# A change to a kernel

A Trainium2 kernel in raw Bass. Each change is traced through the code before it is run; then its result is given, and at the end why.

## The inputs

From the reference program:

~~~python
kernel_name = 'mk_dlrm_tower_d1_rec_r8_3e0854'
~~~

The reference program's inputs, by name, type and shape:

~~~text
dense_ctx: float32 [2048, 16]
ids: int32 [2048, 27]
tbl_0: float32 [1250, 128]
tbl_1: float32 [12500, 128]
tbl_2: float32 [125000, 128]
tbl_3: float32 [1250, 128]
tbl_4: float32 [1000, 128]
tbl_5: float32 [1250, 128]
tbl_6: float32 [12500, 128]
tbl_7: float32 [12500, 128]
tbl_8: float32 [12500, 128]
tbl_9: float32 [1250, 128]
tbl_10: float32 [1250, 128]
tbl_11: float32 [1250, 128]
tbl_12: float32 [1000, 128]
tbl_13: float32 [12500, 128]
tbl_14: float32 [12500, 128]
tbl_15: float32 [1250, 128]
tbl_16: float32 [1000, 128]
tbl_17: float32 [1250, 128]
tbl_18: float32 [12500, 128]
tbl_19: float32 [1000, 128]
tbl_20: float32 [12500, 128]
tbl_21: float32 [1250, 128]
tbl_22: float32 [1000, 128]
tbl_23: float32 [1250, 128]
tbl_24: float32 [1250, 128]
tbl_25: float32 [1000, 128]
tbl_26: float32 [1250, 128]
W_top1: float32 [367, 512]
b_top1: float32 [512]
W_top2: float32 [512, 256]
b_top2: float32 [256]
W_top3: float32 [256, 1]
~~~

## The kernel

This version passes the check below. Lines that stand in the diff are not repeated here, as marked.

~~~python
from contextlib import ExitStack
import concourse.bass as bass
from concourse import mybir
ALU = mybir.AluOpType
ACT = mybir.ActivationFunctionType
F32 = mybir.dt.float32
F32R = mybir.dt.float32r
F16 = mybir.dt.float16
I32 = mybir.dt.int32
P = 128
DMA = 16
# ... lines 12 to 25 stand in the diff
        for j in range(i + 1, F):
            pair[i, j] = len(pair)
    order = [pair[min(i, (i + s) % F), max(i, (i + s) % F)]
             for s in range(F // 2, 0, -1) for i in range(F - 1, -1, -1)]
    return order + list(range(len(pair), rows))
def dlrm_tower(nc, dense_ctx, ids, tables, W1, b1, W2, b2, W3, out):
    batch, F = ids.shape
    D = tables[0].shape[1]
    ND = dense_ctx.shape[1]
    H1, H2 = W1.shape[1], W2.shape[1]
    TILES = batch // P
    UT = 2
    UNITS = TILES // UT
    UB = UT * P
    GROUP = 4
    QP = P // GROUP
    PAIRS = F * (F - 1) // 2
    K1 = -(-(PAIRS + ND) // P)
    C1, C2 = H1 // P, H2 // P
    assert D == P and F <= QP and PAIRS + ND == W1.shape[0] and TILES % UT == 0
    TG = [[f0 + step * n for n in range(count)] for f0, step, count in GATHERED]
    NT = len(TG)
    TH = NT // 2
    assert NT % 2 == 0 and sorted(sum(TG, []) + list(ONEHOT)) == list(range(F))
    slot_of = {f: n for n, f in enumerate(sum(TG, []))}
    NF = len(slot_of)
    NO = len(ONEHOT)
    VR = SPLIT_ROWS
    chunks = [tables[f].shape[0] // VR for f in ONEHOT]
    first_chunk = [sum(chunks[:n]) for n in range(NO)]
    CMAX = max(chunks)
    kinds = sorted(set(chunks))
    RP = NO // 2
    CH = CMAX // 2
    assert all(tables[f].shape[0] % (2 * VR) == 0 and tables[f].shape[0] < 2048 for f in ONEHOT)
# ... lines 61 to 67 stand in the diff
    DRAM_ROWS = F * (S + 2 * F)
    Z_START = F * F - S * F - (F - 1)
    z_parts = [(c, min(P, PAIRS - c * P)) for c in range(K1)]
    dense_row = PAIRS - (K1 - 1) * P
    assert 0 < dense_row and dense_row + ND <= P
# ... lines 73 to 85 stand in the diff
        def bank(name):
            return ctx.enter_context(nc.psum_tensor(name, [P, 4, P], F32))
        def sem(name):
# ... lines 89 to 95 stand in the diff
        W1_sb = [sb(f"W1_sb{n}", [P, K1, H1], F32R) for n in range(2)]
        W2_sb = [sb(f"W2_sb{n}", [P, C1, H2], F32R) for n in range(2)]
        W3_sb = [sb(f"W3_sb{n}", [P, C2], F32R) for n in range(2)]
        W3_raw = sb("W3_raw", [P, C2])
# ... lines 100 to 111 stand in the diff
        Gs_all = sb("Gs_all", [P, F, P])
        Gs = [Gs_all[P // UT * u:P // UT * u + F, :, :] for u in range(UT)]
# ... lines 114 to 119 stand in the diff
        W2_raw = whole[:, 0:C1 * H2].rearrange("p (c n) -> p c n", c=C1)
        Z = whole[:, 0:K1 * UB].rearrange("p (c b) -> p c b", c=K1)
        hidden = whole[:, K1 * UB:(K1 + 2) * UB].rearrange("p (n b) -> p n b", n=2)
        Zs = [sb(f"Zs{n}", [P, K1, UB], F32R) for n in range(2)]
        h1 = [sb(f"h1_{n}", [P, C1, UB], F32R) for n in range(2)]
# ... lines 125 to 132 stand in the diff
            return flat(b)[:, n * UB:(n + 1) * UB]
        ids_landed = sem("ids_landed")
        dense_landed = sem("dense_landed")
        bias_landed = sem("bias_landed")
        cleared = sem("cleared")
# ... lines 138 to 144 stand in the diff
        W_landed = [sem(f"W{n}_landed") for n in (1, 2, 3)]
        W_high = sem("W_high")
        W_low = sem("W_low")
        idx_ready = sem("idx_ready")
        gathered = [sem(f"gathered{q}") for q in range(NT)]
        slot_free = sem("slot_free")
        rows_t_done = sem("rows_t_done")
        rows_t_dve = sem("rows_t_dve")
        rows_t_act = sem("rows_t_act")
# ... lines 154 to 167 stand in the diff
        z_low = sem("z_low")
        m_done = sem("m_done")
        relu_done = sem("relu_done")
        relu_low = sem("relu_low")
        y_ready = sem("y_ready")
        out_landed = sem("out_landed")
        block = ctx.enter_context(nc.Block())
        def wait_since(eng, semaphore, count):
# ... lines 176 to 182 stand in the diff
        def quarter(n):
            table = n // 4 * 2 + n % 2
            count = chunks[table] // 2
            return table, n // 2 % 2 * count, count
        def weight_rows(c):
            return min(P, W1.shape[0] - c * P)
        @block.sync
        def _(sp):
            sp.dma_start(ids_sb[:], ids.rearrange("(p t) f -> p t f", t=TILES)).then_inc(ids_landed, DMA)
            def load_quarter(n):
                table, c0, count = quarter(n)
                if n >= RAW:
                    sp.wait_ge(low_ready, n - RAW + 1)
                sp.dma_start(raw[n % RAW][:, 0:count, :],
                             tables[ONEHOT[table]].rearrange("(p c) d -> p c d", p=VR)[:, c0:c0 + count, :])\
                  .then_inc(raw_landed[n % RAW], DMA)
            load_quarter(0)
            sp.dma_start(rows[:, :, QP:], dense_ctx.rearrange("(p t) f -> p t f", t=TILES)).then_inc(dense_landed, DMA)
            for n in range(1, RAW):
                load_quarter(n)
            with nc.allow_non_contiguous_dma("vectors, once"):
# ... lines 204 to 209 stand in the diff
            sp.wait_ge(rows_t_act, RG)
# ... lines 211 to 223 stand in the diff
                    dst = bass.AP(tensor=scratch.tensor, offset=scratch.offset + start * P,
                                  ap=[[(F - 1) * P, i1 - i0], [F * P, j1 - j0], [1, P]])
                    sp.dma_start(dst, Gs[u][i0:i1, F - j1:F - j0, :]).then_inc(rows_landed[u], DMA)
                if not first:
                    sp.wait_ge(z_low, i)
                sp.dma_start(Z[dense_row:dense_row + ND, K1 - 1, u * P:(u + 1) * P], denseT[:, bass.ts(t, 1), :])\
                  .then_inc(z_landed[u], DMA)
                sp.wait_ge(rows_landed[u], DMA * len(BLOCKS) * (i + 1))
                for c, n in z_parts:
                    start = Z_START + c * P
                    sp.dma_start(Z[0:n, c, u * P:(u + 1) * P], spread_rows[u][start:start + n, :])\
# ... lines 235 to 243 stand in the diff
        @block.gpsimd
        def _(pool):
            def gather_tile(i, u, first):
                t = UT * i + u
                pool.wait_ge(idx_ready, t + 1)
                pool.sem_inc(slot_free, 1)
                for q, group in enumerate(TG):
                    if not first:
                        pool.wait_ge(t_done, NT * (t - 1) + q + 1)
                        pool.sem_inc(slot_free, 1)
                    for f in group:
                        pool.indirect_dma_start(
                            E[:, slot_of[f], :], None, tables[f],
                            bass.IndirectOffsetOnAxis(ap=idx[:, u, f:f + 1], axis=0),
                        ).then_inc(gathered[q], DMA)
            pool.memset(ident[:], 0.0).then_inc(cleared, 1)
            pool.wait_ge(cleared, 1)
            pool.affine_select(out=ident[:], in_=ident[:], compare_op=ALU.not_equal, fill=1.0, base=0,
                               pattern=[[-1, P]], channel_multiplier=1).then_inc(ident_ready, 1)
            for n, c in enumerate(kinds):
                pool.iota(number[n][:], pattern=[[1, c]], base=0, channel_multiplier=c).then_inc(numbers_made, 1)
            gather_tile(0, 0, True)
            gather_tile(0, 1, False)
            with pool.Fori(1, UNITS) as i:
                for u in range(UT):
                    gather_tile(i, u, False)
        @block.tensor
        def _(pe):
            pe.wait_ge(ident_ready, 1)
            pe.wait_ge(rows_ready, 1)
            pe.wait_ge(dense_landed, DMA)
            for g in range(RG):
                for n in range(4):
                    last = pe.transpose(row_banks[g][0:QP + ND, n, :], rows[:, 4 * g + n, :], ident[:])
                last.then_inc(rows_t_done, 1)
            def T(i, u, q, first):
                t = UT * i + u
                pe.wait_ge(gathered[q], DMA * len(TG[q]) * (t + 1))
                if q >= 2 or not first:
                    pe.wait_ge(et_act if q % 2 else et_dve, TH * t + q // 2)
                else:
                    pe.wait_ge(rows_t_dve, RG)
                    pe.wait_ge(rows_t_act, RG)
# ... lines 287 to 298 stand in the diff
                pe.wait_ge(onehot_ready, n + 1)
                if first:
                    pe.wait_ge(low_ready, 2 * h + 2)
# ... lines 302 to 312 stand in the diff
                    for c in range(count):
                        chunk = first_chunk[table] + count * (h % 2) + c
                        for part in (high, low):
                            last = pe.matmul(half(banks[k], 0), part[:, chunk, :], onehot[h % 2][:, k, c, :],
# ... lines 317 to 324 stand in the diff
                    pe.wait_ge(et_dve, TH * t + TH)
# ... lines 326 to 333 stand in the diff
                    moving = ET[:, u, b:b + GROUP, 0:F]
                    last = pe.matmul(flat(psG[s % 2])[:, m * GROUP * F:(m + 1) * GROUP * F],
                                     stationary, moving, start=True, stop=True)
                last.then_inc(g_done, 1)
            def min_units(n):
                return min(n, UNITS) if isinstance(n, int) else n
            def products(out_, weights, values, begins, ends):
                for w, v in ((0, 0), (0, 1), (1, 0)):
# ... lines 342 to 387 stand in the diff
            unit(1)
            with pe.Fori(2, UNITS - 1) as i:
                unit(i)
            unit(UNITS - 1, last_unit=True)
            for s in range(NS):
# ... lines 393 to 399 stand in the diff
            [(W2_raw, W2_sb, lambda w: w[:, :, :])],
            [(W3_raw, W3_sb, lambda w: w[:, :])],
        ]
        def copy_et(eng, copy, i, u, q, first, done):
            t = UT * i + u
            f0, step, count = GATHERED[q]
            eng.wait_ge(t_done, NT * t + q + 1)
            if not first:
# ... lines 408 to 446 stand in the diff
                dve.wait_ge(high_ready, n + 1)
                dve.tensor_tensor(low[:, c0:c0 + count, :], raw[n % RAW][:, 0:count, :],
                                  high[:, c0:c0 + count, :].bitcast(F32), ALU.subtract).then_inc(low_ready, 1)
# ... lines 450 to 463 stand in the diff
                for raw_w, parts, shape in weight_parts[n]:
                    dve.wait_ge(W_high, n + 1)
                    last = dve.tensor_tensor(shape(parts[1]), shape(raw_w), shape(parts[0]).bitcast(F32), ALU.subtract)
                last.then_inc(W_low, 1)
            def split_z_low(i):
                dve.wait_ge(z_high, i + 1)
                for cs, n in z_pieces:
                    last = dve.tensor_tensor(Zs[1][0:n, cs, :], Z[0:n, cs, :], Zs[0][0:n, cs, :].bitcast(F32),
                                             ALU.subtract)
                last.then_inc(z_low, 1)
            def hidden_low(i, m):
                h, n = (h1, m) if m < C1 else (h2, m - C1)
                dve.wait_ge(relu_done, RELUS * i + m + 1)
                dve.tensor_tensor(h[1][:, n, :], hidden[:, m % 2, :], h[0][:, n, :].bitcast(F32), ALU.subtract)\
                   .then_inc(relu_low, 1)
            dve.wait_ge(numbers_made, len(kinds) + 1)
            for h in range(2):
                split_low(2 * h)
# ... lines 482 to 514 stand in the diff
                            write_y(i - 1)
                if first:
                    split_weights_low(1)
                    split_weights_low(2)
            def next_indices(i, u, last_unit):
                if not last_unit:
                    dve.wait_ge(t_done, NT * (UT * i + u) + NT)
                    dve.tensor_copy(idx[:, u:u + 1, :], ids_sb[:, bass.ts(UT * (i + 1) + u, 1), :])\
                       .then_inc(idx_ready, 1)
            def write_y(i):
                dve.wait_ge(m_done, MS * i + MS)
                dve.tensor_copy(y_sb[:, :, bass.ds(UT * i, UT)].rearrange("o p t -> o t p"),
                                half(psO[0], 0)[0:1, :].rearrange("o (t p) -> o t p", t=UT)).then_inc(y_ready, 1)
            unit(0, first=True)
            unit(1)
# ... lines 530 to 542 stand in the diff
            def split_high(n):
                table, c0, count = quarter(n)
                c0 += first_chunk[table]
                act.wait_ge(raw_landed[n % RAW], DMA * (n // RAW + 1))
                act.copy(high[:, c0:c0 + count, :], raw[n % RAW][:, 0:count, :]).then_inc(high_ready, 1)
            def copy_o(i, r, first):
                act.wait_ge(o_done, 2 * RP * i + 2 * r + 2)
                if not first:
                    act.wait_ge(g_done, NS * UT * i)
                for k in range(2):
# ... lines 553 to 571 stand in the diff
                    last = act.copy(shape(parts[0]), shape(raw_w))
                last.then_inc(W_high, 1)
            def split_z_high(i):
                for u in range(UT):
                    act.wait_ge(z_landed[u], ZD * i + ZD)
                wait_since(act, m_done, MS * (i - 1) + C1)
                for cs, n in z_pieces:
                    last = act.copy(Zs[0][0:n, cs, :], Z[0:n, cs, :])
                last.then_inc(z_high, 1)
            split_high(0)
            split_high(1)
# ... lines 583 to 617 stand in the diff
            split_weights_high(2)
            act.wait_ge(bias_landed, 2 * DMA)
            unit(1)
            with act.Fori(2, UNITS - 1) as i:
# ... lines 622 to 633 stand in the diff
    from concourse.bass_utils import run_bass_kernel_spmd
    nc = bacc.Bacc("TRN2", target_bir_lowering=False, num_devices=1)
    arrays, aps = {}, {}
    for name, value in inputs.items():
        if name == "W_top1":
            value = np.asarray(value)[weight_order(inputs["ids"].shape[1], value.shape[0])]
        arrays[f"in_{name}"] = np.ascontiguousarray(value)
        a = arrays[f"in_{name}"]
        aps[name] = nc.dram_tensor(f"in_{name}", a.shape, mybir.dt.from_np(a.dtype), kind="ExternalInput").ap()
    batch, features = inputs["ids"].shape
    out = nc.dram_tensor("y_out", (batch, 1), F32, kind="ExternalOutput").ap()
    dlrm_tower(nc, aps["dense_ctx"], aps["ids"], [aps[f"tbl_{f}"] for f in range(features)],
               aps["W_top1"], aps["b_top1"], aps["W_top2"], aps["b_top2"], aps["W_top3"], out)
    result = run_bass_kernel_spmd(nc, [arrays], core_ids=[0])
    return result.results[0]["y_out"]
~~~

## The check

Each version is built for the chip and then run in the instruction-level simulator with its race detector on. The run must end, and the outputs must be finite and agree with the reference within bounds. A version can fail by a data race, a semaphore race, a deadlock, NaN or inf, wrong values, a read of memory that it has not written, or a refusal by the build. The simulator fills memory that was never written with NaN and refuses most reads of bytes that still belong to an earlier tile.

## Change 1, to the kernel above

~~~diff
--- before.py
+++ after.py
@@ -12,14 +12,6 @@
 SPLIT_ROWS = 125
 ONEHOT = (4, 12, 16, 19, 22, 25, 24, 26)
 GATHERED = ((0, 1, 4), (5, 1, 4), (9, 1, 3), (13, 1, 3), (17, 3, 3), (18, 3, 2))
-def spread(few, many):
-    steps, taken = [], 0
-    for n, step in enumerate(few):
-        steps.append(step)
-        upto = len(many) * (n + 1) // len(few)
-        steps += many[taken:upto]
-        taken = upto
-    return steps
 def weight_order(F, rows):
     pair = {}
     for i in range(F):
@@ -61,7 +53,6 @@
     assert NO % 4 == 0 and all(chunks[2 * r] == chunks[2 * r + 1] for r in range(RP))
     SG = 4
     NS = P // GROUP // SG
-    VQ, AQ = (0,), (1, 2, 3)
     S = F // 2
     assert F % 2 and S * F == PAIRS
     BLOCKS = ((0, S + 1, 1, F, 0), (S + 1, F, S + 2, F, 0), (S + 1, F, 0, S, 1))
@@ -73,13 +64,18 @@
     ZD = DMA * (K1 + 1)
     MS = C1 + C2 + 1
     RELUS = C1 + C2
-    g_steps = [("G", s) for s in range(NS)]
-    o_steps = [("O", h) for h in range(2 * RP)]
-    t_steps = [("T", q) for q in range(NT)]
-    PHASE_A = spread(t_steps, g_steps + o_steps[:RP + 1] + [("Z", 0)] + o_steps[RP + 1:])
-    PHASE_B = [(step[0], int(step[1])) for step in
-               "T0 M0 M1 G0 G1 T1 M2 G2 M3 T2 G3 G4 T3 M4 G5 M5 G6 T4 G7 M6 T5".split()]
-    assert sorted(PHASE_B) == sorted(g_steps + t_steps + [("M", m) for m in range(MS)])
+    def steps(line):
+        return [(step[0], int(step[1])) for step in line.split()]
+    PHASE_A = steps("T0 O0 G0 G1 G2 T1 G3 G4 O1 G5 T2 G6 G7 O2 C0 T3 O3 C1 O4 T4 O5 C2 O6 T5 Z0 O7 C3")
+    PHASE_B = steps("T0 M0 M1 G0 G1 T1 M2 G2 M3 T2 G3 H0 G4 T3 M4 G5 M5 G6 T4 G7 M6 T5 H1")
+    FIRST_A = steps("O0 O1 C0 T0 T1 O2 T2 O3 C1 T3 O4 T4 O5 C2 T5 O6 O7 C3")
+    FIRST_B = steps("T0 G0 G1 T1 G2 H0 G3 T2 G4 H1 G5 T3 G6 T4 G7 T5")
+    every = sorted([("O", h) for h in range(2 * RP)] + [("T", q) for q in range(NT)] * 2 +
+                   [("G", s) for s in range(NS)] + [("H", 0), ("H", 1)] +
+                   [("C", r) for r in range(RP)])
+    assert sorted(FIRST_A + FIRST_B) == every
+    assert sorted(PHASE_A + PHASE_B) == sorted(every + [("G", s) for s in range(NS)] +
+                                               [("M", m) for m in range(MS)] + [("Z", 0)])
     with ExitStack() as ctx:
         def sb(name, shape, dt=F32):
             return ctx.enter_context(nc.sbuf_tensor(name, shape, dt))
@@ -89,7 +85,7 @@
             return ctx.enter_context(nc.semaphore(name))
         ids_sb = sb("ids_sb", [P, TILES, F], I32)
         idx = sb("idx", [P, UT, F], I32)
-        idsT = sb("idsT", [F, TILES, P], F16)
+        idsT = sb("idsT", [NO, TILES, P], F16)
         wide = sb("wide", [P, TILES * P])
         denseT = wide[0:ND, :].rearrange("d (t p) -> d t p", t=TILES)
         y_sb = wide[QP:QP + 1, :].rearrange("o (p t) -> o p t", t=TILES)
@@ -100,12 +96,11 @@
         b1_sb = sb("b1_sb", [P, C1])
         b2_sb = sb("b2_sb", [P, C2])
         ident = sb("ident", [P, P])
-        select = sb("select", [F, NO, VR], F16)
         number = [sb(f"number{c}", [VR, c], I32) for c in kinds]
         numberf = [sb(f"numberf{c}", [VR, c]) for c in kinds]
         high = sb("high", [VR, sum(chunks), D], F32R)
         low = sb("low", [VR, sum(chunks), D], F32R)
-        index = sb("index", [VR, 2, 2, UB])
+        index = sb("index", [VR, NO, UB], F16)
         onehot = [sb(f"onehot{n}", [VR, 2, CH, UB], F32R) for n in range(2)]
         E = sb("E", [P, NF, D])
         ET = sb("ET", [P, UT, P, QP])
@@ -114,6 +109,7 @@
         RAW = F // CH
         raw = [Gs_all[0:VR, n * CH:(n + 1) * CH, :] for n in range(RAW)]
         spread_rows = [nc.dram_tensor(f"spread_rows{u}", [DRAM_ROWS, P], F32, kind="Internal").ap() for u in range(UT)]
+        ids_rows = nc.dram_tensor("ids_rows", [UNITS, NO * UB], F16, kind="Internal").ap()
         whole = sb("whole", [P, K1 * H1])
         rows = whole[:, 0:TILES * (QP + ND)].rearrange("p (t c) -> p t c", t=TILES)
         W1_raw = whole[:, :].rearrange("p (c n) -> p c n", c=K1)
@@ -125,8 +121,8 @@
         h2 = [sb(f"h2_{n}", [P, C2, UB], F32R) for n in range(2)]
         psT = [bank(f"psT{n}") for n in range(2)]
         psG = [bank(f"psG{n}") for n in range(2)]
-        psR = [bank(f"psR{n}") for n in range(2)]
         psO = [bank(f"psO{n}") for n in range(2)]
+        psM = [bank(f"psM{n}") for n in range(2)]
         def flat(b):
             return b[:, :, :].rearrange("p a b -> p (a b)")
         def half(b, n):
@@ -138,7 +134,6 @@
         ident_ready = sem("ident_ready")
         numbers_made = sem("numbers_made")
         rows_ready = sem("rows_ready")
-        select_ready = sem("select_ready")
         raw_landed = [sem(f"raw_landed{n}") for n in range(RAW)]
         high_ready = sem("high_ready")
         low_ready = sem("low_ready")
@@ -154,14 +149,13 @@
         t_done = sem("t_done")
         et_dve = sem("et_dve")
         et_act = sem("et_act")
-        r_done = sem("r_done")
-        index_ready = sem("index_ready")
+        ids_written = sem("ids_written")
+        index_landed = sem("index_landed")
         onehot_ready = sem("onehot_ready")
         o_done = sem("o_done")
         o_copied = sem("o_copied")
         g_done = sem("g_done")
-        gs_dve = sem("gs_dve")
-        gs_act = sem("gs_act")
+        gs_copied = sem("gs_copied")
         rows_landed = [sem(f"rows_landed{u}") for u in range(UT)]
         z_landed = [sem(f"z_landed{u}") for u in range(UT)]
         z_high = sem("z_high")
@@ -176,7 +170,7 @@
             if not (isinstance(count, int) and count <= 0):
                 eng.wait_ge(semaphore, count)
         row_banks = [psT[0], psT[1], psG[0], psG[1]]
-        o_banks = [psO, psG]
+        o_banks = [psO, psM]
         RG = TILES // 4
         assert RG == len(row_banks)
         QUARTERS = 2 * NO
@@ -204,6 +198,20 @@
                 sp.dma_start(W3_raw[:], W3.rearrange("(c p) n -> p (c n)", p=P)).then_inc(W_landed[2], DMA)
                 sp.dma_start(b1_sb[:], b1.rearrange("(c p) -> p c", p=P)).then_inc(bias_landed, DMA)
                 sp.dma_start(b2_sb[:], b2.rearrange("(c p) -> p c", p=P)).then_inc(bias_landed, DMA)
+            def write_ids(g0, g1):
+                sp.wait_ge(rows_t_dve, g1)
+                t0, t1 = 4 * g0, 4 * g1
+                sp.dma_start(ids_rows[t0 // UT:t1 // UT, :].rearrange("i (k b) -> k i b", k=NO),
+                             idsT[:, t0:t1, :].rearrange("k (i u) p -> k i (u p)", u=UT)).then_inc(ids_written, DMA)
+            def load_index(i, first=False):
+                if not first:
+                    sp.wait_ge(onehot_ready, 2 * RP * i)
+                sp.dma_start(index[:].rearrange("v k b -> v (k b)"),
+                             ids_rows[bass.ds(i, 1), :].to_broadcast([VR, NO * UB])).then_inc(index_landed, DMA)
+            write_ids(0, 1)
+            sp.wait_ge(ids_written, DMA)
+            load_index(0, True)
+            write_ids(1, RG)
             for n in range(RAW, QUARTERS):
                 load_quarter(n)
             sp.wait_ge(rows_t_dve, RG)
@@ -211,13 +219,14 @@
             for c in range(K1):
                 n = weight_rows(c)
                 sp.dma_start(W1_raw[0:n, c, :], W1[c * P:c * P + n, :]).then_inc(W_landed[0], DMA)
+            sp.wait_ge(ids_written, 2 * DMA)
+            load_index(1)
             sp.wait_ge(W_low, 1)
             sp.dma_start(W2_raw, W2.rearrange("(c p) n -> p c n", p=P)).then_inc(W_landed[1], DMA)
             sp.wait_ge(W_low, 2)
             def scatter_tile(i, u, first):
                 t = UT * i + u
-                sp.wait_ge(gs_dve, NS * t + NS)
-                sp.wait_ge(gs_act, NS * t + NS)
+                sp.wait_ge(gs_copied, NS * t + NS)
                 for i0, i1, j0, j1, wrap in BLOCKS:
                     scratch = spread_rows[u]
                     start = F * F - (j1 - 1 - i0 + wrap * F) * F - i0
@@ -235,9 +244,12 @@
                       .then_inc(z_landed[u], DMA)
             for u in range(UT):
                 scatter_tile(0, u, True)
-            with sp.Fori(1, UNITS) as i:
+            with sp.Fori(1, UNITS - 1) as i:
+                load_index(i + 1)
                 for u in range(UT):
                     scatter_tile(i, u, False)
+            for u in range(UT):
+                scatter_tile(UNITS - 1, u, False)
             sp.wait_ge(y_ready, UNITS)
             sp.dma_start(out.rearrange("b o -> o b"), y_sb.rearrange("o p t -> o (p t)")).then_inc(out_landed, DMA)
             sp.wait_ge(out_landed, DMA)
@@ -287,12 +299,7 @@
                 for n, f in enumerate(TG[q]):
                     last = pe.transpose(psT[q % 2][:, n, :], E[:, slot_of[f], :], ident[:])
                 last.then_inc(t_done, 1)
-            def R(i, r):
-                for n in range(2):
-                    last = pe.matmul(half(psR[r % 2], n)[0:VR, :], select[:, 2 * r + n, :], idsT[:, bass.ts(i, UT), :],
-                                     start=True, stop=True)
-                last.then_inc(r_done, 1)
-            def O(i, h, first, last_unit):
+            def O(i, h, first):
                 n = 2 * RP * i + h
                 r = h // 2
                 banks = o_banks[r % 2]
@@ -302,11 +309,9 @@
                 if h % 2 == 0:
                     wait_since(pe, o_copied, RP * i + r - 1)
                     if r == 0:
+                        wait_since(pe, y_ready, i - 1)
+                    if r == 1:
                         wait_since(pe, relu_done, RELUS * (i - 1))
-                        wait_since(pe, y_ready, i - 1)
-                    if r == 1 and not first:
-                        pe.wait_ge(gs_dve, NS * UT * i)
-                        pe.wait_ge(gs_act, NS * UT * i)
                 count = chunks[2 * r] // 2
                 for k in range(2):
                     table = 2 * r + k
@@ -317,8 +322,6 @@
                                              start=(h % 2 == 0 and c == 0 and part is high),
                                              stop=(h % 2 == 1 and c == count - 1 and part is low))
                 last.then_inc(o_done, 1)
-                if h % 2 and (r + 2 < RP or not last_unit):
-                    R(i + (r + 2) // RP, (r + 2) % RP)
             def G(i, u, s, first):
                 t = UT * i + u
                 if s == 0:
@@ -326,8 +329,7 @@
                     pe.wait_ge(et_act, TH * t + TH)
                     pe.wait_ge(o_copied, RP * i + RP)
                 if not (first and s < 2):
-                    pe.wait_ge(gs_dve, NS * t + s - 1)
-                    pe.wait_ge(gs_act, NS * t + s - 1)
+                    pe.wait_ge(gs_copied, NS * t + s - 1)
                 for m in range(SG):
                     b = GROUP * (s * SG + m)
                     stationary = ET[:, u, b:b + GROUP, :].rearrange("d b f -> d (b f)")
@@ -342,46 +344,45 @@
                     last = pe.matmul(out_, weights(w), values(v), start=(begins and (w, v) == (0, 0)),
                                      stop=(ends and (w, v) == (1, 0)))
                 return last
-            def M(i, m):
+            def M(i, m, tail=False):
                 if m == 0:
                     pe.wait_ge(z_low, i + 1)
-                    pe.wait_ge(o_copied, RP * min_units(i + 2) - 1)
-                elif m >= 2:
+                    pe.wait_ge(o_copied, RP * min_units(i + 2))
+                if m >= 2 or tail:
                     pe.wait_ge(relu_done, RELUS * i + m - 1)
-                if m in (C1, C1 + C2):
-                    pe.wait_ge(relu_low, RELUS * i + m)
                 if m < C1:
                     for c in range(K1):
                         n = weight_rows(c)
-                        last = products(half(psO[m % 2], 0), lambda w: W1_sb[w][0:n, c, m * P:(m + 1) * P],
+                        last = products(half(psM[m % 2], 0), lambda w: W1_sb[w][0:n, c, m * P:(m + 1) * P],
                                         lambda v: Zs[v][0:n, c, :], c == 0, c == K1 - 1)
                 elif m < C1 + C2:
                     for c in range(C1):
-                        last = products(half(psO[m % 2], 0), lambda w: W2_sb[w][:, c, (m - C1) * P:(m - C1 + 1) * P],
+                        if m == C1:
+                            pe.wait_ge(relu_low, RELUS * i + c + 1)
+                        last = products(half(psM[m % 2], 0), lambda w: W2_sb[w][:, c, (m - C1) * P:(m - C1 + 1) * P],
                                         lambda v: h1[v][:, c, :], c == 0, c == C1 - 1)
                 else:
+                    if tail:
+                        pe.wait_ge(y_ready, i)
                     for c in range(C2):
+                        pe.wait_ge(relu_low, RELUS * i + C1 + c + 1)
                         last = products(half(psO[0], 0)[0:1, :], lambda w: W3_sb[w][:, c:c + 1],
                                         lambda v: h2[v][:, c, :], c == 0, c == C2 - 1)
                 last.then_inc(m_done, 1)
-            pe.wait_ge(rows_t_dve, RG)
-            pe.wait_ge(select_ready, 1)
-            R(0, 0)
-            R(0, 1)
             def unit(i, first=False, last_unit=False):
-                for step, n in PHASE_A:
+                for step, n in FIRST_A if first else PHASE_A:
                     if step == "T":
                         T(i, 0, n, first)
                     elif step == "O":
-                        O(i, n, first, last_unit)
-                    elif step == "G" and not first:
+                        O(i, n, first)
+                    elif step == "G":
                         G(i - 1, 1, n, False)
-                for step, n in PHASE_B:
+                for step, n in FIRST_B if first else PHASE_B:
                     if step == "T":
                         T(i, 1, n, False)
                     elif step == "G":
                         G(i, 0, n, first)
-                    elif not (first or last_unit):
+                    elif step == "M" and not last_unit:
                         M(i - 1, n)
             unit(0, first=True)
             pe.wait_ge(W_low, 3)
@@ -393,7 +394,7 @@
                 G(UNITS - 1, 1, s, False)
             for i in (UNITS - 2, UNITS - 1):
                 for m in range(MS):
-                    M(i, m)
+                    M(i, m, i == UNITS - 1)
         z_pieces = [(slice(0, K1 - 1), P), (slice(K1 - 1, K1), weight_rows(K1 - 1))]
         weight_parts = [
             [(W1_raw, W1_sb, lambda w, cs=cs, n=n: w[0:n, cs, :]) for cs, n in z_pieces],
@@ -408,39 +409,37 @@
                 eng.wait_ge(g_done, NS * (t - UT) + NS)
             dst = ET[:, u, :, f0:f0 + step * (count - 1) + 1:step].rearrange("d p f -> d f p")
             copy(dst, psT[q % 2][:, 0:count, :]).then_inc(done, 1)
-        def copy_gs(eng, copy, i, u, s, quarters, done):
+        def copy_gs(act, i, u, s):
             t = UT * i + u
             if s == 0:
-                wait_since(eng, rows_landed[u], DMA * len(BLOCKS) * i)
-            eng.wait_ge(g_done, NS * t + s + 1)
-            for g in quarters:
+                wait_since(act, rows_landed[u], DMA * len(BLOCKS) * i)
+            act.wait_ge(g_done, NS * t + s + 1)
+            for g in range(GROUP):
                 block = flat(psG[s % 2])[QP * g:QP * g + F, g * F:]
                 src = bass.AP(tensor=block.tensor, offset=block.offset + F - 1,
                               ap=[list(block.ap[0]), [GROUP * F, SG], [-1, F]])
                 dst = Gs[u][:, :, s * SG * GROUP:(s + 1) * SG * GROUP]\
                     .rearrange("i j (n c) -> i n j c", c=GROUP)[:, :, :, g]
-                last = copy(dst, src)
-            last.then_inc(done, 1)
+                last = act.copy(dst, src)
+            last.then_inc(gs_copied, 1)
         @block.vector
         def _(dve):
-            dve.memset(rows[:, :, F:QP], 0.0)
+            dve.memset(rows[:, :, NO:QP], 0.0)
             dve.wait_ge(ids_landed, DMA)
             for u in range(UT):
                 dve.tensor_copy(idx[:, u, :], ids_sb[:, u, :]).then_inc(idx_ready, 1)
-            dve.tensor_copy(rows[:, :, 0:F], ids_sb[:]).then_inc(rows_ready, 1)
+            for r in range(RP):
+                f0, f1 = ONEHOT[2 * r:2 * r + 2]
+                last = dve.tensor_copy(rows[:, :, 2 * r:2 * r + 2], ids_sb[:, :, f0:f1 + 1:f1 - f0])
+            last.then_inc(rows_ready, 1)
             dve.memset(ET[:, :, :, F:], 0.0)
-            dve.wait_ge(ident_ready, 1)
-            for k, f in enumerate(ONEHOT):
-                last = dve.tensor_copy(select[:, k, :], ident[0:F, f:f + 1].to_broadcast([F, VR]))
-            last.then_inc(select_ready, 1)
             dve.wait_ge(numbers_made, len(kinds))
             for n in range(len(kinds)):
                 last = dve.tensor_copy(numberf[n][:], number[n][:])
             last.then_inc(numbers_made, 1)
             for g in range(RG):
                 dve.wait_ge(rows_t_done, g + 1)
-                dve.tensor_scalar(idsT[:, 4 * g:4 * g + 4, :], row_banks[g][0:F, :, :], 2047.0, None, ALU.min)\
-                   .then_inc(rows_t_dve, 1)
+                dve.tensor_copy(idsT[:, 4 * g:4 * g + 4, :], row_banks[g][0:NO, :, :]).then_inc(rows_t_dve, 1)
             def split_low(n):
                 table, c0, count = quarter(n)
                 c0 += first_chunk[table]
@@ -450,14 +449,14 @@
             def H(i, h, first=False):
                 n = 2 * RP * i + h
                 r = h // 2
-                dve.wait_ge(index_ready, RP * i + r + 1)
+                dve.wait_ge(index_landed, DMA * i + DMA)
                 if not first:
                     dve.wait_ge(o_done, n - 1)
                 count = chunks[2 * r] // 2
                 numbers = numberf[kinds.index(chunks[2 * r])]
                 for c in range(count):
                     v = count * (h % 2) + c
-                    last = dve.tensor_scalar(onehot[h % 2][:, :, c, :], index[:, r % 2, :, :],
+                    last = dve.tensor_scalar(onehot[h % 2][:, :, c, :], index[:, 2 * r:2 * r + 2, :],
                                              numbers[:, v:v + 1], None, ALU.is_equal)
                 last.then_inc(onehot_ready, 1)
             def split_weights_low(n):
@@ -482,33 +481,28 @@
                 split_low(2 * h + 1)
                 H(0, h, True)
             def unit(i, first=False, last_unit=False):
-                for step, n in PHASE_A:
+                for step, n in FIRST_A if first else PHASE_A:
                     if step == "T" and n % 2 == 0:
                         copy_et(dve, dve.tensor_copy, i, 0, n, first, et_dve)
                     elif step == "T" and n == NT - 1:
                         next_indices(i, 0, last_unit)
-                    elif step == "O":
-                        if first and n + 2 < 2 * RP:
+                    elif step == "O" and n + 2 < 2 * RP:
+                        if first:
                             split_low(2 * n + 4)
                             split_low(2 * n + 5)
-                        if n + 2 < 2 * RP:
-                            H(i, n + 2)
-                        elif not last_unit:
-                            H(i + 1, n + 2 - 2 * RP)
-                    elif step == "Z" and not first:
+                        H(i, n + 2)
+                    elif step == "Z":
                         split_z_low(i - 1)
-                    elif step == "G" and not first:
-                        copy_gs(dve, dve.tensor_copy, i - 1, 1, n, VQ, gs_dve)
                 if first:
                     split_weights_low(0)
-                for step, n in PHASE_B:
+                for step, n in FIRST_B if first else PHASE_B:
                     if step == "T" and n % 2 == 0:
                         copy_et(dve, dve.tensor_copy, i, 1, n, first, et_dve)
                     elif step == "T" and n == NT - 1:
                         next_indices(i, 1, last_unit)
-                    elif step == "G":
-                        copy_gs(dve, dve.tensor_copy, i, 0, n, VQ, gs_dve)
-                    elif step == "M" and not (first or last_unit):
+                    elif step == "H" and not last_unit:
+                        H(i + 1, n)
+                    elif step == "M" and not last_unit:
                         if n < RELUS:
                             hidden_low(i - 1, n)
                         else:
@@ -530,13 +524,11 @@
             with dve.Fori(2, UNITS - 1) as i:
                 unit(i)
             unit(UNITS - 1, last_unit=True)
-            for s in range(NS):
-                copy_gs(dve, dve.tensor_copy, UNITS - 1, 1, s, VQ, gs_dve)
             for i in (UNITS - 2, UNITS - 1):
-                if i == UNITS - 1:
-                    split_z_low(i)
                 for m in range(RELUS):
                     hidden_low(i, m)
+                if i < UNITS - 1:
+                    split_z_low(i + 1)
                 write_y(i)
         @block.scalar
         def _(act):
@@ -553,19 +545,12 @@
                     last = act.copy(ET[:, :, :, ONEHOT[2 * r + k]],
                                     half(o_banks[r % 2][k], 0).rearrange("d (u p) -> d u p", u=UT))
                 last.then_inc(o_copied, 1)
-            def copy_index(i, r, first=False):
-                n = RP * i + r
-                act.wait_ge(r_done, n + 1)
-                if not first:
-                    act.wait_ge(onehot_ready, 2 * n - 2)
-                act.copy(index[:, r % 2, :, :], flat(psR[r % 2])[0:VR, :].rearrange("v (n b) -> v n b", n=2))\
-                   .then_inc(index_ready, 1)
             def relu(i, m):
                 act.wait_ge(m_done, MS * i + m + 1)
                 wait_since(act, relu_low, RELUS * i + m - 1)
                 h, n, b = (h1, m, b1_sb) if m < C1 else (h2, m - C1, b2_sb)
-                act.activation(h[0][:, n, :], half(psO[m % 2], 0), ACT.Relu, bias=b[:, n:n + 1])
-                act.activation(hidden[:, m % 2, :], half(psO[m % 2], 0), ACT.Relu, bias=b[:, n:n + 1]).then_inc(relu_done, 1)
+                act.activation(h[0][:, n, :], half(psM[m % 2], 0), ACT.Relu, bias=b[:, n:n + 1])
+                act.activation(hidden[:, m % 2, :], half(psM[m % 2], 0), ACT.Relu, bias=b[:, n:n + 1]).then_inc(relu_done, 1)
             def split_weights_high(n):
                 act.wait_ge(W_landed[n], DMA * (K1 if n == 0 else 1))
                 for raw_w, parts, shape in weight_parts[n]:
@@ -583,35 +568,29 @@
             for g in range(RG):
                 act.wait_ge(rows_t_done, g + 1)
                 act.copy(denseT[:, 4 * g:4 * g + 4, :], row_banks[g][QP:QP + ND, :, :]).then_inc(rows_t_act, 1)
-            copy_index(0, 0, True)
             split_high(2)
             split_high(3)
-            copy_index(0, 1, True)
             def unit(i, first=False, last_unit=False):
-                for step, n in PHASE_A:
+                for step, n in FIRST_A if first else PHASE_A:
                     if step == "T" and n % 2:
                         copy_et(act, act.copy, i, 0, n, first, et_act)
-                    elif step == "O":
-                        if first and n + 2 < 2 * RP:
-                            split_high(2 * n + 4)
-                            split_high(2 * n + 5)
-                        if n % 2:
-                            copy_o(i, n // 2, first)
-                            r = n // 2 + 2
-                            if r < RP or not last_unit:
-                                copy_index(i + r // RP, r % RP)
-                    elif step == "Z" and not first:
+                    elif step == "O" and first and n + 2 < 2 * RP:
+                        split_high(2 * n + 4)
+                        split_high(2 * n + 5)
+                    elif step == "C":
+                        copy_o(i, n, first)
+                    elif step == "Z":
                         split_z_high(i - 1)
-                    elif step == "G" and not first:
-                        copy_gs(act, act.copy, i - 1, 1, n, AQ, gs_act)
+                    elif step == "G":
+                        copy_gs(act, i - 1, 1, n)
                 if first:
                     split_weights_high(0)
-                for step, n in PHASE_B:
+                for step, n in FIRST_B if first else PHASE_B:
                     if step == "T" and n % 2:
                         copy_et(act, act.copy, i, 1, n, first, et_act)
                     elif step == "G":
-                        copy_gs(act, act.copy, i, 0, n, AQ, gs_act)
-                    elif step == "M" and n < RELUS and not (first or last_unit):
+                        copy_gs(act, i, 0, n)
+                    elif step == "M" and n < RELUS and not last_unit:
                         relu(i - 1, n)
             unit(0, first=True)
             split_weights_high(1)
@@ -622,12 +601,12 @@
                 unit(i)
             unit(UNITS - 1, last_unit=True)
             for s in range(NS):
-                copy_gs(act, act.copy, UNITS - 1, 1, s, AQ, gs_act)
+                copy_gs(act, UNITS - 1, 1, s)
             for i in (UNITS - 2, UNITS - 1):
-                if i == UNITS - 1:
-                    split_z_high(i)
                 for m in range(RELUS):
                     relu(i, m)
+                if i < UNITS - 1:
+                    split_z_high(i + 1)
 def kernel(**inputs):
     import numpy as np
     import concourse.bacc as bacc
~~~

### Trace

1. Hunks in order.
 - `spread` is dropped, and `VQ, AQ` with it. The step lists become four literals, with new letters C (copy_o) and H.
 - `idsT` shrinks to [NO, TILES, P]. `select` goes. `index` becomes [VR, NO, UB] F16. DRAM `ids_rows` [UNITS, NO*UB] F16 is added.
 - Banks psR go and psM arrives. `o_banks` becomes [psO, psM].
 - Semaphores select_ready, r_done, index_ready, gs_dve and gs_act go. ids_written, index_landed and gs_copied arrive.
 - SP gets `write_ids` and `load_index`.
 - PE loses R and gets new waits in O, G and M.
 - ACT alone runs copy_gs. DVE fills `rows` from the one-hot columns and H reads `index`.

2. Step lists. NT = 6, RP = 4, NS = 32/4 = 8, C1 + C2 + 1 = MS. PHASE_B holds M0..M6, so MS = 7. FIRST_A has O0-7, C0-3 and T0-5. FIRST_B has T0-5, G0-7, H0 and H1. The asserts hold: PHASE_A contributes O, T, 8 G, C0-3 and Z0; PHASE_B contributes T, G0-7, H0, H1 and M.

3. Columns of `rows`. The pairs of ONEHOT are (4,12), (16,19), (22,25), (24,26). `ids_sb[:, :, f0:f1 + 1:f1 - f0]` gives f0 and f1, and the steps are 8, 3, 3, 2. Each is two elements. The memset covers NO:QP, and the dense DMA covers QP:, so all columns are written. The transpose puts column k on partition k, and `row_banks[g][0:NO]` reads partitions 0-7. The four copies write different columns, and only the last increments rows_ready. DVE completes its queue in order (strict FIFO), and the old memset relied on the same thing.

4. F16 values. The old clamp at 2047 existed because ids of huge tables were converted. Now only ONEHOT tables are carried, with `shape[0] < 2048`, so every id is exact in F16. `number` in fp32 is p*c + j. `is_equal` with an F16 tensor and an fp32 scalar [P,1] is legal: the scalar is converted on load, and two-scalar dtype sharing does not arise. The output is F32R as before.

5. write_ids(0,1). It waits rows_t_dve ≥ 1. t0 = 0, t1 = 4, rows 0..2 of ids_rows. The source `idsT[:, 0:4, :]` becomes k, i, (u p), with u p contiguous. The destination is "i (k b) -> k i b". Shapes are [8,2,256] on both sides, and partition is dim 0. RG = 4, so TILES = 16 and UNITS = 8. write_ids(1,4) waits 4 and writes rows 2..8. The first wait, `sp.wait_ge(ids_written, DMA)`, comes before the second write is issued, so 16 can only come from the first write. The second wait is 32. Can two DMAs share it? They are serialised by the wait.

6. load_index(0). The destination `index[:].rearrange("v k b -> v (k b)")` is [125, 2048] and the source is one row broadcast to 125. ds(0,1) lies in the first write. `index[:]` with three dims is fine. load_index(1) is issued after ids_written ≥ 32 and waits onehot_ready ≥ 2*RP*1 = 8.
 Are all eight H(0,·) done before it on DVE? DVE runs H(0,0..1), then O0..O5 in FIRST_A give H(0,2..7), which need nothing from W1_raw. The SP loads of W1 precede this wait. DVE's `split_weights_low(0)` comes after FIRST_A, so no circle forms.
 H(1,·) waits index_landed ≥ 32. Could onehot_ready reach 8 while H(0) still reads? onehot_ready fires on the last op's completion, which is after the reads.
 In the loop, `load_index(i + 1)` for i = 1..6 waits 8(i+1), so load_index(2) waits 16. H(1,7) occurs in unit 1's PHASE_A.

7. Does SP's blocked position starve others? SP order: scatter(0,0), scatter(0,1), loop i=1: load_index(2) waits H(1,0..7), then scatter(1,·). scatter(0,1) needs gs_copied ≥ 16, which is G(0,1,·) in unit 1's PHASE_A. It also waits rows_landed, its own. scatter(0,·) feeds Z via z_landed, and ACT's split_z_high(0) sits at Z0 of unit 1, after O6 T5.
 G7 of unit 1 comes before O2, so ACT has copied all of it before Z0. DVE split_z_low(0) sits at Z0 and H(1,7) belongs to O5, earlier in DVE order. So load_index(2) clears without Z. Next, scatter(1,0) waits z_low ≥ 1, set by DVE at Z0, and gs_copied ≥ 24.
 H(2,0) in PHASE_B of unit 1 waits index_landed ≥ 48. load_index(2) was issued after scatter(0,1), which is done by then. No circle.
 In unit 0, H0 in FIRST_B is H(1,0): it waits index_landed ≥ 32, load_index(1). That SP instruction sits after the W1_raw loads, which wait rows_t_dve and other left-out lines at 211, and before `W_low ≥ 1`. W_landed[0] then feeds the weights. Fine.

8. H's wait on o_done. H(i,h) waits o_done ≥ n - 1 where n = 8i + h. H(1,0): o_done ≥ 7, so O(0,6) done; it reused onehot[0], whose last reader is O(0,6), number 7. H(1,1) waits 8. O0-7 are all issued in FIRST_A on PE. Good.
 In unit 1, O(1,0) waits onehot_ready ≥ 9, and H(1,0) is in unit 0's FIRST_B. H(i, n+2) at O n: O0 gives H(i,2), which waits o_done ≥ 8i+1. Good.

9. PE order in unit 0. FIRST_A "O0 O1 C0 T0 T1 O2 ...". O0: `wait_since(pe, o_copied, RP*i + r - 1)`, -1 skipped. psO bank is fresh, and the row banks are psT and psG, untouched by O. For r = 1 the bank is psM; `relu_done` at negative count is skipped. r = 2 (O4): psO again; o_copied ≥ 1, from C0. r = 3 (O6): psM, o_copied ≥ 2. ACT order: O0 split_high, O1 split_high, C0, T1, and so on. C0 waits o_done ≥ 2. split_high(n) needs raw_landed from SP's load_quarter(n), which waits low_ready ≥ n - RAW + 1.
 SP now inserts `write_ids(0,1)`, a wait, load_index(0) and write_ids(1,4) before load_quarter(RAW..). RAW = F // CH. Together they need rows_t_dve ≥ 4 from DVE, which runs those copies before the H preamble. PE transposes need rows_ready, ident and dense_landed, all earlier. No circle.

10. T in unit 0. T(0,u0,q<2) waits rows_t_dve and rows_t_act ≥ RG before psT. G(0,0,0) in FIRST_B writes psG[0], a row bank. T0 and T1 earlier on PE waited both row semaphores ≥ 4, so psG's readers finished. Good.

11. ACT deadlock question: copy_o(i, r, first) not first waits g_done ≥ NS*UT*i = 16i, meaning G(i-1,1,7) done, as ET's one-hot columns are being rewritten. In PHASE_A, PE reaches G7 before O2; C0 sits after O2 in ACT order. ACT's G0-7 copies for i-1 precede it, so gs_copied flows. Fine.
 For T1 in PHASE_A: copy_et waits g_done ≥ NS*(t-UT)+NS, with t = 2i, u=0: G(i-1,0) done in the previous PHASE_B. Good. In PHASE_B T1, t = 2i+1: G(i-1,1) done. Good.

12. G(i,0,0) in PHASE_B waits o_copied ≥ 4i+4, and C3 ends ACT's PHASE_A. et_dve and et_act ≥ 6i+3 come from phase A. G(i-1,1,0) in PHASE_A needs et ≥ TH*t+TH with t=2i-1: T5 of PHASE_B. PE's T0 and O0 come earlier in PHASE_A. Fine. `first and s < 2` skip, otherwise gs_copied ≥ 8t+s-1. At s=0, t=2: 15, i.e. G6 of t=1, the previous user of psG[0]. At s=1: 16. Good.

13. psM shared between O and M. O2 of unit i (r=1) writes psM after relu_done ≥ RELUS(i-1), i.e. relu for unit i-2, which is M of PHASE_B in unit i-1. Correct. r=1 also waits o_copied ≥ 4i, C3 of the previous unit. M(i-1,0) in unit i waits o_copied ≥ RP*min_units(i-1+2) = 4(i+1): all C of unit i. It overwrites psM[0] after C3. At tail units 6 and 7: 4*8 = 32, met.
 M1 uses psM[1], covered by M0's wait in PE order. m≥2 waits relu_done ≥ 6i+m-1, which is relu m-2. For m = 6 the output is psO[0]: o_copied covers C2. y of the previous unit: `wait_since(y_ready, i-1)` guards O0, which M6 of unit i-1 follows. Between consecutive M6 in tail, `y_ready ≥ i` with i = 7 means units 0..6 written. For i=6 in the tail, M6 follows O0 of unit 7 (y_ready ≥ 6). Good. Tail M(7,0), M(7,1) wait relu_done ≥ 41 and 42: relu 4 and 5 of unit 6. Good.

14. M's relu_low waits. For m = C1 = 4, c = 0..3: relu_low ≥ 6i + c+1. For m=5 none, already covered. For m=6: relu_low ≥ 6i+4+c+1, c<2. h1 reuse: relu(i,0) overwrites h1[0] after m_done(i,0), and M(i-1,5) preceded it. Hidden: relu waits relu_low ≥ 6i+m-1. DVE hidden_low(i,m) writes h1[1], read by M(i-1,4..5), which precede. h2 for M(i-1,6) likewise.

15. DVE/PE circle in M4: M4 waits relu_low up to hidden_low(3); DVE's PHASE_B order is T0 M0 M1 G T1 M2 M3 T2 H0 T3(ACT) M4. H0 waits o_done only plus index_landed ≥ 16(i+2), from load_index(i+1) which waits onehot_ready 8(i+1), before scatter(i,·) on SP, after scatter(i-1,1).
 scatter(i-1,1) needs gs_copied of G(i-1,1), phase A of unit i, and `z_low ≥ i-1`. All earlier. Tail units: H skipped for last unit; index load stops at UNITS-1 = 7, since load_index(7) is at i=6. Good.

16. Zs reuse. split_z_high(i-1) at Z0 of unit i waits m_done ≥ 7(i-2)+4: M of unit i-2 in the previous PHASE_B. split_z_low writes Zs[1] after z_high, thus after the same. In the tail, ACT: relu(6,·), then split_z_high(7), which waits m_done ≥ 46, met by M(6,3). DVE: hidden_low(6), split_z_low(7), write_y(6). PE's M(7,0) waits z_low ≥ 8. M(7,6) waits y_ready ≥ 7, after. M(6,6) precedes and needs only relu_low. No circle. Unit 0 has no Z, and unit 1's M(0,·) needs z_low ≥ 1.

17. The last unit: PHASE_B with M skipped; PHASE_A for i=7 does Z0 for 6, so M(6) has z_low 7. `hidden` and Z share `whole` with W1_raw; Z writes start after W_low ≥ 2 as before. `rows` aliases W1_raw: the printed wait `rows_t_dve, RG` stays ahead of W1 loads.

18. The Gs/raw alias: copy_gs(0,0,0) writes Gs_all over `raw`. In unit 0 it follows FIRST_A in ACT order, but DVE's split_low readers of raw must finish. G(0,0,0) waits o_copied ≥ 4, which needs O(0,7), which waited `low_ready ≥ 2h+2` = 16. ACT waits g_done, so the order chains. Earlier DVE wrote Gs too; now only ACT does.
 The u=1 slice starts at partition 64 with raw on 0..124: the same chain covers it.

19. Wait values and loop registers. gs_copied: one increment per copy_gs, 8 per tile. scatter waits NS*t+NS. rows_landed reuse at s == 0: copy_gs(i,u,0) waits DMA*3*i, so old Gs was read. In PHASE_A, copy_gs(i-1,1,0) on ACT waits rows_landed[1] ≥ 48(i-1), from scatter(i-2,1), which SP issues after load_index(i-1) and z_low ≥ i-2. load_index(i-1) needs H(i-2,7). All earlier.
 Could load_index(i) on SP, which precedes scatter(i-1,0), stall copy_gs(i,0,0) in PHASE_B of unit i? It needs rows_landed[0] ≥ 48i, scatter(i-1,0), behind load_index(i), needing H(i-1,7). Done in unit i-1. Fine.

20. Remaining DMA rules. The semaphore index_landed has one load in flight at a time: load_index(i+1) waits onehot 8(i+1), whose H waited index_landed 16(i+1). z_landed and rows_landed are untouched. The ids_rows read is ordered by ids_written on SP itself. PSUM: row-bank g is read by DVE (partitions 0-7) and ACT (32+), in different quadrants, since QP = 32. psG is read by ACT alone now, psO by ACT and DVE at ordered times. Space: index shrinks to 4 KiB from 4 KiB (2*2*256*4 = 4096; 8*256*2 = 4096), select goes. No growth. Banks number 8 still.

21. Weighing. No fault was found. The riskiest access is M writing psM, which O and copy_o share; `pe.wait_ge(o_copied, RP * min_units(i + 2))` and the relu_done wait at r == 1 close it. Residual risk lies in left-out lines and in the builder's view of the broadcast DMA. The forecast is a pass.

Verdict before the run: it passes the check (chance of passing: 77 in 100).

### Result

The version passed the check.

## Why change 1 passed

A near version deadlocked:

~~~text
DeadlockException: Deadlock detected!
simulate(): machine quiescent with 37 timeline(s) still parked — deadlock:
  core 0 I-111: parked on SemWait { wait: SyncWait { sync_type: semaphore, id: 139, ant_name: Some("gs_copied"), wait_mode: sem_ge_imm, wait_value: Some(16), wait_reg: None }, receive_overhead_ns: 0 }
  core 0 I-2354: parked on SemWait { wait: SyncWait { sync_type: semaphore, id: 136, ant_name: Some("o_done"), wait_mode: sem_ge_imm, wait_value: Some(11), wait_reg: None }, receive_overhead_ns: 7 }
[cut]
~~~

From that version to this one:

~~~diff
--- before.py
+++ after.py
@@ -67,10 +67,11 @@
     def steps(line):
         return [(step[0], int(step[1])) for step in line.split()]
-    PHASE_A = steps("T0 O0 G0 G1 G2 T1 G3 G4 O1 G5 T2 G6 G7 O2 T3 O3 O4 T4 O5 O6 T5 Z0 O7")
+    PHASE_A = steps("T0 O0 G0 G1 G2 T1 G3 G4 O1 G5 T2 G6 G7 O2 C0 T3 O3 C1 O4 T4 O5 C2 O6 T5 Z0 O7 C3")
     PHASE_B = steps("T0 M0 M1 G0 G1 T1 M2 G2 M3 T2 G3 H0 G4 T3 M4 G5 M5 G6 T4 G7 M6 T5 H1")
-    FIRST_A = steps("O0 O1 T0 T1 O2 T2 O3 T3 O4 T4 O5 T5 O6 O7")
+    FIRST_A = steps("O0 O1 C0 T0 T1 O2 T2 O3 C1 T3 O4 T4 O5 C2 T5 O6 O7 C3")
     FIRST_B = steps("T0 G0 G1 T1 G2 H0 G3 T2 G4 H1 G5 T3 G6 T4 G7 T5")
     every = sorted([("O", h) for h in range(2 * RP)] + [("T", q) for q in range(NT)] * 2 +
-                   [("G", s) for s in range(NS)] + [("H", 0), ("H", 1)])
+                   [("G", s) for s in range(NS)] + [("H", 0), ("H", 1)] +
+                   [("C", r) for r in range(RP)])
     assert sorted(FIRST_A + FIRST_B) == every
     assert sorted(PHASE_A + PHASE_B) == sorted(every + [("G", s) for s in range(NS)] +
@@ -574,10 +575,9 @@
                     if step == "T" and n % 2:
                         copy_et(act, act.copy, i, 0, n, first, et_act)
-                    elif step == "O":
-                        if first and n + 2 < 2 * RP:
-                            split_high(2 * n + 4)
-                            split_high(2 * n + 5)
-                        if n % 2:
-                            copy_o(i, n // 2, first)
+                    elif step == "O" and first and n + 2 < 2 * RP:
+                        split_high(2 * n + 4)
+                        split_high(2 * n + 5)
+                    elif step == "C":
+                        copy_o(i, n, first)
                     elif step == "Z":
                         split_z_high(i - 1)
~~~

The easiest place to break is the moment ACT starts `copy_o`. It waits `act.wait_ge(g_done, NS * UT * i)`, which is all of G(i-1,1), while ACT alone now runs `copy_gs`, and PE's G(s) waits `pe.wait_ge(gs_copied, NS * t + s - 1)`. ACT must therefore have copied G5 before it waits on G7.

The line that keeps this right is `PHASE_A`: "G6 G7 O2 C0", read through `elif step == "C"`, puts every copy of G ahead of C0.

The near version called `copy_o(i, n // 2, first)` at odd O, so C0 ran at O1, before G5. In unit 1, ACT has made 8 + 5 = 13 copies and parks for `g_done` of 16. PE's G7 needs 8 + 7 - 1 = 14. Neither moves.

The message fits. `gs_copied` 16 is likely SP's wait in `scatter_tile(0, 1)`. `o_done` 11 is likely DVE's H(1,4), waiting for O(1,2), which stands behind G7 on PE. The ACT and PE waits themselves are in the cut part. The deciding order of the waits comes from the code's step lists; the message shows the result.

The trace in hindsight. The forecast was right. Step 11 decided it: "C0 sits after O2 in ACT order. ACT's G0-7 copies for i-1 precede it", which is exactly the order the near version lacked. Recounted, its wait counts hold, but some remarks are false. Step 15 lists G and T1 in DVE's order, though both copies are ACT's work in this version. Step 16 says M(6,6) needs only relu_low, though it also waits relu_done ≥ 41, which its relu_low counts imply. Step 20 says index shrinks, though its own count gives 4 KiB both times.

Steps 14 to 16 take C1 as 4. The printed lines and shapes give it: H1 = 512 and H2 = 256, so C1 = 4 and C2 = 2, and MS = 7. Steps 7 and 21 speak of left-out lines, but the marked lines all stand in the diff: the waits just before the W1 loads are those for `rows_t_dve` and `rows_t_act`.

The pass settles, for the simulator, the broadcast load of `index`. It settles nothing about the chip.

To carry over. When copies are moved onto one engine that also waits for the whole producer group, write that engine's steps in order beside the producer's. Count, at each wait, the copies already made against those the producer still needs.
